# Attention tail of each tile (value product, residual, second norm, router, token copy) delayed by one or two iterations across all engines

A Trainium2 kernel in raw Bass, reviewed for correctness before it was run.

## The reference

~~~python
import numpy as np
import jax
import jax.numpy as jnp
def _softmax(x, axis=-1):
    return jax.nn.softmax(x, axis=axis)
def _gelu(x):
    return jax.nn.gelu(x, approximate=True)
def _silu(x):
    return jax.nn.silu(x)
def _sigmoid(x):
    return jax.nn.sigmoid(x)
def _layernorm(x, axis=-1, eps=1e-05):
    m = jnp.mean(x, axis=axis, keepdims=True)
    v = jnp.var(x, axis=axis, keepdims=True)
    return (x - m) / jnp.sqrt(v + eps)
def _scatter_add(tgt, idx, src, axis=0):
    return tgt.at[idx].add(src)
def _segment_sum(src, seg, n):
    return jax.ops.segment_sum(src, seg, n)
kernel_name = 'mk_audio_tower_d1_tok_audfeat512_r4_056e57'
def setup_inputs(seed: int=0):
    np.random.seed(seed)
    _w = jnp.asarray
    def _rec_inputs():
        import jax
        import jax.numpy as jnp
        _rk = jax.random.key(seed)
        x = -0.00190633 + 1.00279 * jax.random.normal(jax.random.fold_in(_rk, 1), (64, 64, 7), jnp.float32)
        return x
    x = _rec_inputs()
    def _L0_tok_setup():
        import jax, jax.numpy as jnp
        import numpy as np
        SIG_DEPTH = 4
        def _outer(a, b):
            return (a[:, :, None] * b[:, None, :]).reshape(a.shape[0], -1)
        key = jax.random.key(seed)
        k1, k2 = jax.random.split(key)
        B, L, Cin = (64, 64, 7)
        out_dim = 128
        C = Cin + 1
        sig_channels = sum((C ** k for k in range(1, SIG_DEPTH + 1)))
        inp = jax.random.normal(k1, (B, L, Cin), dtype=jnp.float32)
        W = jax.random.normal(k2, (out_dim, sig_channels), dtype=jnp.float32) * 0.02
        b = jnp.zeros((out_dim,), dtype=jnp.float32)
        return {'inp': inp, 'W': W, 'b': b}
    _L0_tok_all = _L0_tok_setup()
    _L0_tok_in = {k: v for k, v in _L0_tok_all.items() if k in ('W', 'b')}
    del _L0_tok_all
    def _L0_attn_setup():
        import jax, jax.numpy as jnp
        import numpy as np
        HEADS = 8
        DIM_HEAD = 64
        NEG_MAX = -jnp.finfo(jnp.float32).max
        def _sn_weight(W, u, sigma):
            v = jax.lax.stop_gradient(W @ u)
            v = v / jnp.linalg.norm(v)
            u2 = jax.lax.stop_gradient(W.T @ v)
            u2 = u2 / jnp.linalg.norm(u2)
            v = jax.lax.stop_gradient(v)
            u2 = jax.lax.stop_gradient(u2)
            sig = jnp.einsum('c,cd,d->', v, W, u2)
            return W / sig * sigma
        key = jax.random.key(seed)
        ks = jax.random.split(key, 5)
        dim, inner = (128, HEADS * DIM_HEAD)
        x = jax.random.normal(ks[0], (4, 512, dim), dtype=jnp.float32)
        w_qkv = 0.02 * jax.random.normal(ks[1], (3 * inner, dim), dtype=jnp.float32)
        u_qkv = jax.random.normal(ks[2], (dim,), dtype=jnp.float32)
        u_qkv = u_qkv / jnp.linalg.norm(u_qkv)
        w_out = 0.02 * jax.random.normal(ks[3], (dim, inner), dtype=jnp.float32)
        b_out = jnp.zeros((dim,), dtype=jnp.float32)
        u_out = jax.random.normal(ks[4], (inner,), dtype=jnp.float32)
        u_out = u_out / jnp.linalg.norm(u_out)
        sigma_qkv = jnp.array(1.0, dtype=jnp.float32)
        sigma_out = jnp.array(1.0, dtype=jnp.float32)
        temperature = jnp.log(jnp.array(DIM_HEAD ** (-0.5), dtype=jnp.float32))
        return {'x': x, 'w_qkv': w_qkv, 'u_qkv': u_qkv, 'sigma_qkv': sigma_qkv, 'w_out': w_out, 'b_out': b_out, 'u_out': u_out, 'sigma_out': sigma_out, 'temperature': temperature}
    _L0_attn_all = _L0_attn_setup()
    _L0_attn_in = {k: v for k, v in _L0_attn_all.items() if k in ('w_qkv', 'u_qkv', 'sigma_qkv', 'w_out', 'b_out', 'u_out', 'sigma_out', 'temperature')}
    del _L0_attn_all
    def _L0_ffn_setup():
        import jax, jax.numpy as jnp
        import numpy as np
        E = 8
        K = 1
        D = 128
        I = 512
        B, T = (2, 512)
        key = jax.random.key(seed)
        ks = jax.random.split(key, 7)
        s = 0.02
        x = jax.random.normal(ks[0], (B, T, D), jnp.float32)
        gate_w = jax.random.normal(ks[1], (E, D), jnp.float32) * s
        w1 = jax.random.normal(ks[2], (E, I, D), jnp.float32) * s
        w2 = jax.random.normal(ks[3], (E, D, I), jnp.float32) * s
        w3 = jax.random.normal(ks[4], (E, I, D), jnp.float32) * s
        sw1 = jax.random.normal(ks[5], (I, D), jnp.float32) * s
        sw2 = jax.random.normal(ks[6], (D, I), jnp.float32) * s
        return {'x': x, 'gate_w': gate_w, 'w1': w1, 'w2': w2, 'w3': w3, 'sw1': sw1, 'sw2': sw2}
    _L0_ffn_all = _L0_ffn_setup()
    _L0_ffn_in = {k: v for k, v in _L0_ffn_all.items() if k in ('gate_w', 'w1', 'w2', 'w3', 'sw1', 'sw2')}
    del _L0_ffn_all
    return {'x': x, 'L0_tok_W': _L0_tok_in['W'], 'L0_tok_b': _L0_tok_in['b'], 'L0_attn_w_qkv': _L0_attn_in['w_qkv'], 'L0_attn_u_qkv': _L0_attn_in['u_qkv'], 'L0_attn_sigma_qkv': _L0_attn_in['sigma_qkv'], 'L0_attn_w_out': _L0_attn_in['w_out'], 'L0_attn_b_out': _L0_attn_in['b_out'], 'L0_attn_u_out': _L0_attn_in['u_out'], 'L0_attn_sigma_out': _L0_attn_in['sigma_out'], 'L0_attn_temperature': _L0_attn_in['temperature'], 'L0_ffn_gate_w': _L0_ffn_in['gate_w'], 'L0_ffn_w1': _L0_ffn_in['w1'], 'L0_ffn_w2': _L0_ffn_in['w2'], 'L0_ffn_w3': _L0_ffn_in['w3'], 'L0_ffn_sw1': _L0_ffn_in['sw1'], 'L0_ffn_sw2': _L0_ffn_in['sw2']}
def reference(x, L0_tok_W, L0_tok_b, L0_attn_w_qkv, L0_attn_u_qkv, L0_attn_sigma_qkv, L0_attn_w_out, L0_attn_b_out, L0_attn_u_out, L0_attn_sigma_out, L0_attn_temperature, L0_ffn_gate_w, L0_ffn_w1, L0_ffn_w2, L0_ffn_w3, L0_ffn_sw1, L0_ffn_sw2):
    import jax
    import jax.numpy as jnp
    def _L0_tok_ref(inp, W, b):
        import jax, jax.numpy as jnp
        import numpy as np
        SIG_DEPTH = 4
        def _outer(a, b):
            return (a[:, :, None] * b[:, None, :]).reshape(a.shape[0], -1)
        B, L, Cin = inp.shape
        t = jnp.broadcast_to(jnp.linspace(0.0, 1.0, L, dtype=inp.dtype)[None, :, None], (B, L, 1))
        x = jnp.concatenate([t, inp], axis=-1)
        C = Cin + 1
        d = SIG_DEPTH
        dx = jnp.transpose(x[:, 1:] - x[:, :-1], (1, 0, 2))
        init = tuple((jnp.zeros((B, C ** (k + 1)), x.dtype) for k in range(d)))
        def step(levels, v):
            e = [v]
            for k in range(1, d):
                e.append(_outer(e[-1], v) / (k + 1))
            new = []
            for k in range(d):
                acc = levels[k] + e[k]
                for i in range(k):
                    acc = acc + _outer(levels[i], e[k - 1 - i])
                new.append(acc)
            sig = jnp.concatenate(new, axis=-1)
            return (tuple(new), sig)
        _, sigs = jax.lax.scan(step, init, dx)
        sigs = jnp.transpose(sigs, (1, 0, 2))
        return sigs @ W.T + b
    def _L0_attn_ref(x, w_qkv, u_qkv, sigma_qkv, w_out, b_out, u_out, sigma_out, temperature):
        import jax, jax.numpy as jnp
        import numpy as np
        HEADS = 8
        DIM_HEAD = 64
        NEG_MAX = -jnp.finfo(jnp.float32).max
        def _sn_weight(W, u, sigma):
            v = jax.lax.stop_gradient(W @ u)
            v = v / jnp.linalg.norm(v)
            u2 = jax.lax.stop_gradient(W.T @ v)
            u2 = u2 / jnp.linalg.norm(u2)
            v = jax.lax.stop_gradient(v)
            u2 = jax.lax.stop_gradient(u2)
            sig = jnp.einsum('c,cd,d->', v, W, u2)
            return W / sig * sigma
        b, n, _ = x.shape
        Wq = _sn_weight(w_qkv, u_qkv, sigma_qkv)
        qkv = x @ Wq.T
        q, k, v = jnp.split(qkv, 3, axis=-1)
        def heads(t):
            return t.reshape(b, n, HEADS, DIM_HEAD).transpose(0, 2, 1, 3)
        q, k, v = (heads(q), heads(k), heads(v))
        dots = jnp.einsum('bhid,bhjd->bhij', q, k) * jnp.exp(temperature)
        eye = jnp.eye(n, dtype=bool)
        dots = jnp.where(eye, NEG_MAX, dots)
        attn = jax.nn.softmax(dots, axis=-1)
        out = jnp.einsum('bhij,bhjd->bhid', attn, v)
        out = out.transpose(0, 2, 1, 3).reshape(b, n, HEADS * DIM_HEAD)
        Wo = _sn_weight(w_out, u_out, sigma_out)
        return out @ Wo.T + b_out
    def _L0_ffn_ref(x, gate_w, w1, w2, w3, sw1, sw2):
        import jax, jax.numpy as jnp
        import numpy as np
        E = 8
        K = 1
        D = 128
        I = 512
        B, T = (2, 512)
        xf = x.reshape(-1, D)
        logits = xf @ gate_w.T
        wts, idx = jax.lax.top_k(logits, K)
        wts = jax.nn.softmax(wts, axis=-1)
        comb = jnp.einsum('nke,nk->ne', jax.nn.one_hot(idx, E, dtype=xf.dtype), wts)
        h = jax.nn.silu(jnp.einsum('nd,eid->nei', xf, w1)) * jnp.einsum('nd,eid->nei', xf, w3)
        y = jnp.einsum('nei,edi->nd', h * comb[:, :, None], w2)
        y = y + jax.nn.gelu(xf @ sw1.T, approximate=False) @ sw2.T
        return y.reshape(x.shape)
    h = _L0_tok_ref(x, L0_tok_W, L0_tok_b)
    h = h + _L0_attn_ref(_layernorm(h, axis=-1), L0_attn_w_qkv, L0_attn_u_qkv, L0_attn_sigma_qkv, L0_attn_w_out, L0_attn_b_out, L0_attn_u_out, L0_attn_sigma_out, L0_attn_temperature)
    h = h + _L0_ffn_ref(_layernorm(h, axis=-1), L0_ffn_gate_w, L0_ffn_w1, L0_ffn_w2, L0_ffn_w3, L0_ffn_sw1, L0_ffn_sw2)
    return h
_drawn_inputs = setup_inputs
def setup_inputs(seed=0):
    import zlib
    import numpy as np
    out = dict(_drawn_inputs(seed))
    spreads = {'L0_tok_b': (0.0, 0.8), 'L0_attn_b_out': (0.0, 0.8)}
    factors = {'L0_attn_w_qkv': 4.773,
     'L0_attn_u_qkv': 8.0,
     'L0_attn_w_out': 4.83,
     'L0_attn_u_out': 8.0,
     'L0_ffn_gate_w': 8.0,
     'L0_ffn_w1': 8.0,
     'L0_ffn_w2': 8.0,
     'L0_ffn_w3': 8.0,
     'L0_ffn_sw1': 8.0,
     'L0_ffn_sw2': 8.0}
    for name, (base, spread) in spreads.items():
        noise = np.random.default_rng([zlib.crc32(name.encode()), seed]).standard_normal(out[name].shape)
        drawn = base * np.exp(spread * noise) if base else spread * noise
        out[name] = jnp.asarray(drawn.astype(out[name].dtype))
    for name, factor in factors.items():
        out[name] = (out[name] * factor).astype(out[name].dtype)
    return out
~~~

## The kernel before

This version passed the check below.

Parts that the change does not touch are left out, as marked.

~~~python
from contextlib import ExitStack
import concourse.bass as bass
from concourse import mybir
F32 = mybir.dt.float32
F32R = mybir.dt.float32r
BF16 = mybir.dt.bfloat16
I32 = mybir.dt.int32
U32 = mybir.dt.uint32
ALU = mybir.AluOpType
ACT = mybir.ActivationFunctionType
AX = mybir.AxisListType.X
P = 128
SEQS, LEN, CHANNELS = 64, 64, 8
TILES = SEQS * LEN // P
DIM = 128
HEADS, HEAD_DIM = 8, 64
PAIRS = HEADS // 2
INNER = HEADS * HEAD_DIM
EXPERTS, HIDDEN = 8, 512
HC = HIDDEN // P
SORTED = TILES + EXPERTS - 1
ROW = DIM + 1
C2 = CHANNELS * CHANNELS
C3 = C2 * CHANNELS
FEW = 1 + CHANNELS
LOW = FEW + C2
FEW_STEP = 16
STACKED = C2 + 2 * FEW_STEP + FEW
UC = C3 // P
EPS = 1e-5
NO_TOKEN = 1 << 20
SUM_BANKS = (3, 2, 4, 5)
E2_STEPS = (7, 9, 10, 11)
FIRST_GROUP_STEPS, SECOND_GROUP_STEPS = 13, 16
EXPERT_UNROLL = 8
GROUP = 4
GROUPS = TILES // GROUP
LAST, LAST_BUT_ONE = TILES - 1, TILES - 2
FILL = SORTED // 3
SMALL_STEPS, NORM_STEPS, ROUTE_STEPS = 20, 10, 21
SQUARED_STEP = 6
# ... lines 42 to 45 left out
def build(nc, x_next, x_prev, w_low, w_high, tok_b, wqkv, u_qkv, wout_t, wout, u_out, b_out,
          scalars, gate_t, w13_t, w2_t, sw1_t, sw2_t, square, mask_c, steps, out):
    with ExitStack() as ctx:
        def sb(name, shape, dt=F32):
            return ctx.enter_context(nc.sbuf_tensor(name, shape, dt))
        def sem(name):
            return ctx.enter_context(nc.semaphore(name))
        x2T_dram = nc.dram_tensor("x2_columns", [P, TILES * P], F32, kind="Internal").ap()
        sorted_rows = nc.dram_tensor("sorted_rows", [SORTED * P, ROW], F32, kind="Internal").ap()
# ... lines 55 to 196 left out
        B = [ctx.enter_context(nc.psum_tensor(f"bank{n}", [P, 512], F32)) for n in range(8)]
# ... lines 198 to 249 left out
        def _(sp):
# ... lines 251 to 278 left out
            def by_head(t):
                for hh in range(2):
                    sp.wait_ge(vo_sb, 2 * t + (hh + 1))
                    if hh == 0 and not is_tile(t, 0):
                        sp.wait_ge(att_psum, t)
                    for s in range(2):
                        sp.dma_start(xvp[hh * LEN:(hh + 1) * LEN, s, :, :],
                                     xvo[s * LEN:(s + 1) * LEN, hh, :, :]).then_inc(xv_moved, 16)
            def spill(t):
                sp.wait_ge(x2T_sb, t + 1)
# ... lines 289 to 298 left out
            load_group(1)
            with sp.Fori(2 * GROUP, TILES - 2) as t:
                by_head(t + 1)
                spill(t)
# ... lines 303 to 310 left out
            for g in range(GROUPS):
# ... lines 312 to 317 left out
                if g == GROUPS - 3:
                    sp.wait_ge(scattered, 16 * TILES)
                    for j in range(2):
                        sp.dma_start(rows[:, j, :], sorted_rows[j * P:(j + 1) * P, :]).then_inc(rows_in[j], 16)
            with sp.Fori(2, SORTED - 2, 2) as j:
                for k in range(2):
                    sp.wait_ge(rT_psum, j + (k - 1))
# ... lines 325 to 330 left out
        def _(pool):
            nc.gpsimd.memset(powers[:, 0:1], -0.5).then_inc(powers_set, 1)
            nc.gpsimd.memset(powers[:, 1:2], 0.5).then_inc(powers_set, 1)
            pool.wait_ge(powers_set, 2)
            nc.gpsimd.memset(low_tile[:], 0.0).then_inc(pads_zeroed, 1)
            nc.gpsimd.memset(fill[:, :, 0:DIM], 0.0)
            nc.gpsimd.memset(fill[:, :, DIM:ROW].bitcast(I32), NO_TOKEN).then_inc(filled, 1)
            G = nc.gpsimd
            def by3(t):
                return t[:].rearrange("p (o a c) -> p o a c", o=1, c=CHANNELS)
            def level3(s, first=False):
                if not first:
                    pool.wait_ge(s3_psum, s)
                G.tensor_tensor(by3(e3), spread(low[:, bass.ds(s, 1), 1 + CHANNELS:LOW], 3, [P, 1, C2, CHANNELS]),
                                spread(v[:, bass.ds(s, 1), :], 2, [P, 1, C2, CHANNELS]), ALU.mult) \
                    .then_inc(e3_ready, 1)
            def level3_rest(s, first=False):
                if not first:
                    pool.wait_ge(u4_sb, s)
                G.tensor_tensor(by3(g4), spread(g3[:, bass.ds(s, 1), :], 3, [P, 1, C2, CHANNELS]),
                                spread(vh[:, bass.ds(s, 1), :], 2, [P, 1, C2, CHANNELS]), ALU.mult) \
                    .then_inc(g4_ready, 1)
                pool.wait_ge(e3_hi, s + 1)
                G.tensor_tensor(e3l[:], e3[:], e3h[:].bitcast(F32), ALU.subtract).then_inc(e3_lo, 1)
            def add_channels(s):
                pool.wait_ge(z_sb, 2 * s + 2)
                G.tensor_tensor(z4[:], z[:, 0:4, :], z[:, 4:8, :], ALU.add).then_inc(tree, 1)
                pool.wait_ge(tree, 3 * s + 1)
                G.tensor_tensor(z4[:, 0:2, :], z4[:, 0:2, :], z4[:, 2:4, :], ALU.add).then_inc(tree, 1)
                pool.wait_ge(tree, 3 * s + 2)
                G.tensor_tensor(z1[:], z4[:, 0, :], z4[:, 1, :], ALU.add).then_inc(tree, 1)
            def root(n, done, t):
                pool.wait_ge(done, 3 * t + 3)
                G.tensor_tensor(rstd[:, n, 1:2], rstd[:, n, 0:1], powers[:, 0:1], ALU.pow) \
                    .then_inc(rooted[n], 1)
            def iteration(i, f, u, acc):
                if f:
                    level3(i + 3)
                if acc:
                    root(0, ln1, i + 1)
                if f:
                    level3_rest(i + 3)
                if u:
                    add_channels(i + 2)
                root(1, ln2, i)
            def remainder(out_, x_, hi):
                G.tensor_tensor(out_, x_, hi.bitcast(F32), ALU.subtract).then_inc(w_lo_pool, 1)
            pool.wait_ge(small, 5)
            per = 512 // C2
            for ts in (slice(0, per), slice(per, TILES)):
                shape = [P, ts.stop - ts.start, CHANNELS, CHANNELS]
                G.tensor_tensor(g3[:, ts, :].rearrange("p t (a c) -> p t a c", c=CHANNELS),
                                spread(t4[:, ts, :], 3, shape), spread(v3[:, ts, :], 2, shape), ALU.mult) \
                    .then_inc(g3_outer, 1)
            pool.wait_ge(small, FIRST_GROUP_STEPS)
            level3(0, True)
            level3_rest(0, True)
            pool.wait_ge(w_hi, UC)
            remainder(whigh[:, 1, UC - 1, :], whigh_in[:, UC - 1, :], whigh[:, 0, UC - 1, :])
            level3(1)
            level3_rest(1)
            pool.wait_ge(w_hi, UC + 1)
            lo_rows = slice(0, C2 + FEW)
            remainder(wlow[lo_rows, 1, :], wlow_in[lo_rows, 1, :], wlow[lo_rows, 1, :])
            pool.wait_ge(ld_w, 32)
            pool.wait_ge(ld_sn, 64)
            pool.wait_ge(s2_psum, 4)
            G.tensor_tensor(wu_terms[:, 0:3 * INNER].rearrange("p (c d) -> p c d", d=DIM), wqkv_sb,
                            spread(uq[:], 1, [P, 3 * INNER // P, DIM]), ALU.mult)
            G.tensor_tensor(wu_terms[:, 3 * INNER:], wout_sb, uo, ALU.mult).then_inc(wu_ready, 1)
            add_channels(0)
            level3(2)
            level3_rest(2)
            root(0, ln1, 0)
            pool.wait_ge(norm_step, SQUARED_STEP)
            G.tensor_tensor(fac[:, 2:4], fac[:, 2:4], powers[:, 1:2].to_broadcast([P, 2]), ALU.pow) \
                .then_inc(norm_root, 1)
            pool.wait_ge(small, SMALL_STEPS)
            add_channels(1)
            with pool.Fori(0, TILES - 3) as i:
                iteration(i, True, True, True)
            iteration(TILES - 3, False, True, True)
            iteration(TILES - 2, False, False, True)
            iteration(TILES - 1, False, False, False)
            nc.gpsimd.iota(x2[:, :, DIM:ROW].bitcast(I32), pattern=[[P, TILES], [1, 1]], base=0,
                           channel_multiplier=1).then_inc(ids_written, 1)
            pool.wait_ge(pos_ready, 1)
            pool.wait_ge(x2_kept, TILES)
            pool.wait_ge(ids_written, 1)
            for t in range(TILES):
                nc.gpsimd.indirect_dma_start(
                    out=sorted_rows[:, :], out_offset=bass.IndirectOffsetOnAxis(ap=pos[:, t:t + 1], axis=0),
                    in_=x2[:, t, :], in_offset=None).then_inc(scattered, 16)
            for g in range(GROUPS):
                pool.wait_ge(out_sent[g], 16)
            for j in range(SORTED):
                pool.wait_ge(y_done, j + 1)
                nc.gpsimd.indirect_dma_start(
                    out=out[:, :], out_offset=bass.IndirectOffsetOnAxis(ap=ids[:, j:j + 1], axis=0),
                    in_=y[:, j % 2, :], in_offset=None, bounds_check=TILES * P - 1, oob_is_err=False,
                    compute_op=ALU.add).then_inc(y_sent[j % 2], 16)
            pool.wait_ge(y_sent[0], 16 * ((SORTED + 1) // 2))
            pool.wait_ge(y_sent[1], 16 * (SORTED // 2))
        @block.scalar
        def _(a):
            A = nc.scalar
# ... lines 437 to 444 left out
            def low_features(s, first=False):
                if not first:
                    a.wait_ge(u4_psum, s)
                A.copy(low_tile[:, 0:3 * C2].rearrange("p (n a) -> p n a", n=3),
# ... lines 449 to 455 left out
            def x_hi(t):
                a.wait_ge(xT_psum, t + 1)
                A.copy(xTh[:], B[3][:, 2 * P:3 * P]).then_inc(xT_hi, 1)
                A.copy(xT[:], B[3][:, 2 * P:3 * P]).then_inc(xT_hi, 1)
            def x2_transposed(t, first=False):
                a.wait_ge(x2T_psum, t + 1)
                if not first:
                    a.wait_ge(x2T_sent, 16 * t)
                A.copy(x2t[:], B[4][:, 0:P]).then_inc(x2T_sb, 1)
            def keep_x2(t):
                a.wait_ge(x2_ready, t + 1)
                A.copy(x2[:, bass.ds(t, 1), 0:DIM].rearrange("p o d -> p (o d)"), x2n[:]).then_inc(x2_kept, 1)
            def iteration(i, f, acc, prev=True, second=False):
                for n in range(2):
                    a.wait_ge(g_psum, 2 * i + (n + 1))
                    A.activation(xqk[:, :, 4 * n:4 * n + 4, :],
                                 B[5 + n][:].rearrange("p (s h k) -> p s h k", s=2, h=4),
                                 ACT.Copy, scale=fac[:, 1:2]).then_inc(g_sb, 1)
                for n in range(2):
                    a.wait_ge(vo_psum, 2 * i + (n + 1))
                    if n == 0 and prev:
                        a.wait_ge(xv_moved, 64 * i)
                    A.copy(xvo[:, n, :, :].rearrange("p c d -> p (c d)"), B[7 - 2 * n][:]) \
                        .then_inc(vo_sb, 1)
                if is_tile(i, LAST):
                    x_group_hi(1, 1)
                if f:
                    low_features(i + 3)
                if prev:
                    keep_x2(i - 1)
                if f:
                    level3_hi(i + 3)
                a.wait_ge(shifted, i + 1)
                A.activation(prob[:], prob[:], ACT.Exp).then_inc(exp_done, 1)
                if acc:
                    x_hi(i + 1)
                if is_tile(i, LAST):
                    gelus(0, 0, range(HC - 1, HC))
                a.wait_ge(p_psum, i + 1)
                A.copy(pt[:].rearrange("k c s q -> k (c s q)"), B[6][:]).then_inc(pT_sb, 1)
                if prev:
                    x2_transposed(i - 1, second)
                if f:
                    features_hi(i + 3)
                if is_tile(i, LAST_BUT_ONE):
                    a.wait_ge(tree, 3 * TILES - 2)
                    gelus(0, 0, range(HC - 1))
                if is_tile(i, LAST):
                    gelus(1, 1, range(2))
                    a.wait_ge(up_psum, HC)
                    x_group_hi(2, 0)
# ... lines 507 to 525 left out
            low_features(2)
            x_hi(0)
            features_hi(2)
            a.wait_ge(norm_step, NORM_STEPS)
            a.wait_ge(small, SMALL_STEPS)
            a.wait_ge(fill_sent, 16 * (SORTED // FILL))
            iteration(0, True, True, False)
            a.wait_ge(ld_sw, 32)
            A.copy(sw1[:, 0, :], sw1_in).then_inc(sw_hi, 1)
            iteration(1, True, True, True, True)
            with a.Fori(2, TILES - 3) as i:
                iteration(i, True, True)
            iteration(TILES - 3, False, True)
            def x_group_hi(g, k):
                a.wait_ge(xg_loaded[k], (g - k) * 8 + 16)
                A.copy(xgh[k], xg_in[:, k, :]).then_inc(xg_hi, 1)
            def gelus(g, k, chunks=range(HC)):
                for c in chunks:
                    a.wait_ge(up_psum, g * HC + (c + 1))
                    A.activation(gelu[k][c], B[c][:], ACT.Gelu).then_inc(gelu_done, 1)
            a.wait_ge(y_psum, 2 * TILES)
            x_group_hi(0, 0)
            iteration(TILES - 2, False, True)
            iteration(TILES - 1, False, False)
            keep_x2(TILES - 1)
            x2_transposed(TILES - 1)
            a.wait_ge(att_psum, TILES)
            gelus(1, 1, range(2, HC))
            x_group_hi(3, 1)
            a.wait_ge(ld_w13, 16)
            with a.Fori(2, GROUPS - 3, 2) as g:
                for k in range(2):
                    a.wait_ge(down_psum, g + (k - 1))
                    gelus(g + k, k)
# ... lines 560 to 582 left out
            for j in range(3):
                silu(j + 1, (j + 1) % 2)
                rows_transposed(j + 2, j % 2)
                if j >= 1:
                    result(j - 1, (j - 1) % 2, False)
            with a.Fori(3, SORTED - 3, 2) as i:
                for k in range(2):
                    silu(i + (k + 1), k)
# ... lines 591 to 596 left out
        def _(d):
            V = nc.vector
# ... lines 599 to 660 left out
            def layer_norm(n, done, t, src, dst):
# ... lines 662 to 666 left out
                V.tensor_scalar(rstd[:, n, 0:1], meanvar[:, n, 1:2], EPS, None, ALU.add).then_inc(done, 1)
                def finish():
                    d.wait_ge(rooted[n], t + 1)
                    return V.tensor_scalar(dst, src, meanvar[:, n, 0:1], rstd[:, n, 1:2], ALU.subtract, ALU.mult)
                return finish
            def weigh(s, half, first=False):
                cs = slice(half * 4, half * 4 + 4)
                d.wait_ge(y_psum, 2 * s + (half + 1))
                if half == 0 and not first:
                    d.wait_ge(tree, 3 * s - 2)
                V.tensor_tensor(z[:, cs, :], B[1 + half][:].rearrange("p (c d) -> p c d", c=4),
# ... lines 678 to 698 left out
            def features_lo(s):
# ... lines 700 to 705 left out
                remainder(lowt[rows_, 1, :], B[3][rows_, 3 * P:], lowt[rows_, 1, :], u4_lo)
            def residual(t):
                d.wait_ge(att_psum, t + 1)
                d.wait_ge(h_biased, t + 1)
                V.scalar_tensor_tensor(tile_h(t), B[7][:, 0:DIM], fac[:, 6:7], tile_h(t), ALU.mult, ALU.add) \
                    .then_inc(h2_done, 1)
            def second_norm(t, first=False):
                if not first:
                    d.wait_ge(x2_kept, t)
                    d.wait_ge(x2T_psum, t)
                d.wait_ge(h2_done, t + 1)
                carry()
                finish = layer_norm(1, ln2, t, tile_h(t), x2n[:])
                return lambda: finish().then_inc(x2_ready, 1)
            def keep_logits(t):
                d.wait_ge(lg_psum, t + 1)
                V.tensor_copy(one(logits[:, bass.ds(t, 1), :]), B[4][:, P:P + EXPERTS]).then_inc(lg_sb, 1)
            def x_group_lo(g, k):
                d.wait_ge(xg_hi, g + 1)
                remainder(xgl[k], xg_in[:, k, :], xgh[k], xg_lo)
            def iteration(i, f, u, acc, prev=True):
                if is_tile(i, LAST_BUT_ONE):
                    x_group_lo(0, 0)
                if acc:
                    first_norm(i + 1)
                if is_tile(i, LAST):
                    x_group_lo(1, 1)
                d.wait_ge(s_psum, i + 1)
                sc = B[4][:].rearrange("p (c k) -> p c k", k=LEN)
                V.tensor_reduce(rowmax[:], sc, AX, ALU.max).then_inc(soft, 1)
                d.wait_ge(soft, i + 1)
                V.tensor_tensor(prob[:], sc, spread(rowmax[:], 2, [P, HEADS, LEN]), ALU.subtract) \
                    .then_inc(shifted, 1)
                if acc:
                    first_norm_finish(i + 1)
                d.wait_ge(exp_done, i + 1)
                V.reduce_sum(rinv[:, 0, :], prob[:], axis=AX).then_inc(summed, 1)
                d.wait_ge(summed, 2 * i + 1)
                V.reciprocal(rinv[:, 1, :], rinv[:, 0, :]).then_inc(summed, 1)
                d.wait_ge(summed, 2 * i + 2)
                V.tensor_tensor(prob[:], prob[:], spread(rinv[:, 1, :], 2, [P, HEADS, LEN]), ALU.mult) \
                    .then_inc(normalised, 1)
                if acc:
                    x_lo(i + 1)
                if u:
                    weigh(i + 2, 0)
                if f:
                    level4(i + 3)
                if prev:
                    keep_logits(i - 1)
                residual(i)
                if u:
                    weigh(i + 2, 1)
                finish = second_norm(i, not prev)
                if f:
                    features_lo(i + 3)
                finish()
            features_lo(0)
            after(rest_made)
            add_s2(1)
            assert n_small == SECOND_GROUP_STEPS
            add_s2(2)
            add_s2(3)
            assert n_small == SMALL_STEPS
            d.wait_ge(ld_c, 80)
            V.tensor_copy(ident_b[:], ident).then_inc(consts_cast, 1)
# ... lines 772 to 815 left out
            nstep(V.tensor_tensor(fac[:, 1:2], fac[:, 4:5], fac[:, 4:5], ALU.mult))
            nstep(V.tensor_tensor(fac[:, 1:2], fac[:, 1:2], fac[:, 0:1], ALU.mult))
            nstep(V.tensor_tensor(fac[:, 6:7], fac[:, 4:5], fac[:, 5:6], ALU.mult))
            assert n_norm == NORM_STEPS
            weigh(1, 1)
            features_lo(2)
            iteration(0, True, True, True, False)
            d.wait_ge(sw_hi, 1)
            remainder(sw1[:, 1, :], sw1_in, sw1[:, 0, :], sw_lo)
            with d.Fori(1, TILES - 3) as i:
                iteration(i, True, True, True)
            iteration(TILES - 3, False, True, True)
            iteration(TILES - 2, False, False, True)
            V.memset(zeros[:], 0.0)
            iteration(TILES - 1, False, False, False)
            keep_logits(TILES - 1)
            x_group_lo(2, 0)
            def add_shared(g, k):
                d.wait_ge(down_psum, g + 1)
                hg = h[:, bass.ds(g * GROUP, GROUP), :].rearrange("p t d -> p (t d)")
                V.tensor_tensor(hg, hg, B[5 + k][:], ALU.add).then_inc(added, 1)
            n_route = 0
            def rstep(ins):
                nonlocal n_route
                ins.then_inc(route, 1)
                n_route += 1
                d.wait_ge(route, n_route)
            te = [P, TILES, EXPERTS]
            d.wait_ge(lg_sb, TILES)
            rstep(V.tensor_reduce(best[:, 0, :], logits[:], AX, ALU.max))
            rstep(V.tensor_tensor(pick[:], logits[:], spread(best[:, 0, :], 2, te), ALU.is_equal))
# ... lines 847 to 852 left out
            rstep(V.tensor_tensor_scan(incl[:].rearrange("p e t -> p (e t)"),
                                       tot[:].rearrange("p e t -> p (e t)"), zeros[:], 0.0, ALU.add, ALU.add))
            last = incl[:, :, TILES - 1]
            start, count, ntiles, end_t, base = (rt[:, n, :] for n in range(5))
            V.memset(start[:, 0:1], 0.0)
            rstep(V.tensor_copy(start[:, 1:EXPERTS], last[:, 0:EXPERTS - 1]))
            rstep(V.tensor_tensor(count, last, start, ALU.subtract))
            rstep(V.tensor_tensor(over[:], spread(count, 2, [P, EXPERTS, TILES]),
                                  spread(tile_edges, 1, [P, EXPERTS, TILES]), ALU.is_gt))
# ... lines 862 to 878 left out
            assert n_route == ROUTE_STEPS
            with d.Fori(2, GROUPS - 3, 2) as g:
                for k in range(2):
                    x_group_lo(g + (k + 2), k)
# ... lines 883 to 923 left out
        def _(pe):
            T = nc.tensor
            def mm(out_, lhsT, rhs, start=True, stop=True):
                return T.matmul(out_, lhsT, rhs, start=start, stop=stop)
            def col(c, n=P):
                return slice(c * n, (c + 1) * n)
            def place(hd):
                return hd % 2 * PAIRS + hd // 2
            pe.wait_ge(ld_sq, 16)
            pe.wait_ge(small, 1)
            mm(B[1][:, 0:TILES * CHANNELS], before, v[:].rearrange("p t c -> p (t c)")).then_inc(s1_psum, 1)
            per = 512 // C2
            for n in range(TILES // per):
# ... lines 937 to 939 left out
            def weight_products(banks, left, right):
                for n in range(2):
                    rows_ = slice(n * HEAD_DIM, (n + 1) * HEAD_DIM)
                    for c in range(PAIRS):
                        last = mm(banks[n][:, col(c)], wqkv_sb[rows_, left + c, :], right[rows_, c, :])
                    last.then_inc(ww_psum, 1)
            def norm_columns():
                nq = 3 * INNER // P
                pe.wait_ge(norm_step, 1)
                pe.wait_ge(qkw_sb, 2)
                for c in range(nq):
                    mm(B[6][0:1, 0:DIM], wu[:, c:c + 1], wqkv_sb[:, c, :], c == 0, c == nq - 1)
                mm(B[7][0:1, :], wu[:, nq:nq + 1], wout_sb).then_inc(norm_mm, 1)
            def sum_level3(s):
                pe.wait_ge(e3_lo, s + 1)
                mm(B[0][:], before_r[:], e3h[:], True, False)
                mm(B[0][:], before_r[:], e3l[:], False, True).then_inc(s3_psum, 1)
            def features(s, read=True):
                pe.wait_ge(u4_sb, s + 1)
                for c in range(UC):
                    T.transpose(B[0][:, col(c)], u4[:, col(c)], ident)
                pe.wait_ge(low_ready, 2 * s + 2)
                if read:
                    pe.wait_ge(xT_lo, s - 1)
                T.transpose(B[3][:, 0:P], low_tile[:, 0:P], ident)
                T.transpose(B[3][:, 3 * P:], low_tile[:, P:], ident).then_inc(u4_psum, 1)
            def project(s, lo, hi, first=False):
                if lo == 0:
                    if not first:
                        pe.wait_ge(z_sb, 2 * s)
                    pe.wait_ge(u4_hi, 2 * s + 2)
                    pe.wait_ge(u4_lo, 3 * s + 3)
                for n in range(lo, hi):
                    half_, c = divmod(n, UC + 1)
                    if first:
                        pe.wait_ge(w_lo if c < UC - 1 else w_lo_pool, c + 1 if c < UC - 1 else c - UC + 2)
                    bank, cols = B[1 + half_][:], col(half_, 512)
                    if c < UC:
                        mm(bank, uth[:, c, :], whigh[:, 0, c, cols], c == 0, False)
                        mm(bank, uth[:, c, :], whigh[:, 1, c, cols], False, False)
                        mm(bank, utl[:, c, :], whigh[:, 0, c, cols], False, False)
                    else:
                        mm(bank, lowt[:, 0, :], wlow[:, 0, cols], False, False)
                        mm(bank, lowt[0:STACKED, 1, :], wlow[0:STACKED, 1, cols], False, True).then_inc(y_psum, 1)
            def accumulate(s):
                pe.wait_ge(tree, 3 * s + 3)
                mm(B[3][:, P:P + DIM], upto, z1[:]).then_inc(h_psum, 1)
            def x_columns(t):
                pe.wait_ge(xn_ready, t + 1)
                T.transpose(B[3][:, 2 * P:3 * P], xn[:], ident).then_inc(xT_psum, 1)
            def three(out_, lhs, rhs):
                mm(out_, lhs[0], rhs[0], True, False)
                mm(out_, lhs[0], rhs[1], False, False)
                return mm(out_, lhs[1], rhs[0], False, True)
            def x2_columns(t):
                pe.wait_ge(x2_ready, t + 1)
                T.transpose(B[4][:, 0:P], x2n[:], ident).then_inc(x2T_psum, 1)
            def router(t):
                pe.wait_ge(x2T_sb, t + 1)
                mm(B[4][:, P:P + EXPERTS], x2t[:], gateT[:]).then_inc(lg_psum, 1)
            def up(g, k, chunks=range(HC), first=False):
                pe.wait_ge(xg_lo, g + 1)
                for c in chunks:
                    if not first:
                        pe.wait_ge(gelu_done, g * HC + (c + 1 - HC))
                    three(B[c][:], [sw1[:, n, col(c)] for n in range(2)], (xgh[k], xgl[k])) \
                        .then_inc(up_psum, 1)
            def down(g, k, tiles=range(GROUP), first=False):
                pe.wait_ge(gelu_done, (g + 1) * HC)
                if not first:
                    pe.wait_ge(added, g - 1)
                for t in tiles:
                    for c in range(HC):
                        last = mm(B[5 + k][:, col(t)], gelu[k][c][:, col(t)], sw2[:, c, :],
                                  c == 0, c == HC - 1)
                if GROUP - 1 in tiles:
                    last.then_inc(down_psum, 1)
            def iteration(i, f, u, acc, prev=True):
                x = (xTh[:], xTl[:])
                pe.wait_ge(xT_hi, 2 * i + 2)
                if prev:
                    pe.wait_ge(vo_sb, 2 * i)
                for hd in range(HEADS):
                    by_head = B[5 + hd // 4][:].rearrange("p (s h k) -> p h s k", s=2, h=4)
                    last = mm(by_head[:, hd % 4, :, :], qkw[:, place(hd), :], xT[:])
                    if hd % 4 == 3:
                        last.then_inc(g_psum, 1)
                pe.wait_ge(xT_lo, i + 1)
                if prev:
                    pe.wait_ge(h2_done, i)
                three(B[7][:], x, [vow[:, n, 0:512] for n in range(2)]).then_inc(vo_psum, 1)
                pe.wait_ge(g_sb, 2 * i + 1)
                three(B[5][:], x, [vow[:, n, 512:] for n in range(2)]).then_inc(vo_psum, 1)
                if u:
                    project(i + 2, 0, 1)
                if acc:
                    accumulate(i + 1)
                pe.wait_ge(g_sb, 2 * i + 2)
                T.matmul(B[4][:], ident_b[:], mask[:], start=True, stop=False)
                for s in range(2):
                    last = mm(B[4][col(s, LEN), :], xT[:, col(s, LEN)],
                              xqk[:, s, :, :].rearrange("p h k -> p (h k)"), False, True)
                last.then_inc(s_psum, 1)
                if u:
                    project(i + 2, 1, 5)
                if is_tile(i, LAST_BUT_ONE):
                    pe.wait_ge(z_sb, 2 * TILES)
                    pe.wait_ge(sw_lo, 1)
                    up(0, 0, range(HC - 1), True)
                if is_tile(i, LAST):
                    up(0, 0, range(HC - 1, HC), True)
                    up(1, 1, range(HC - 1))
                if acc:
                    x_columns(i + 1)
                if u:
                    project(i + 2, 5, 8)
                pe.wait_ge(normalised, i + 1)
                for c in range(PAIRS):
                    last = T.transpose(B[6][:, col(c)], prob[:, 2 * c:2 * c + 2, :].rearrange("p h k -> p (h k)"),
                                       ident)
                last.then_inc(p_psum, 1)
                if prev:
                    x2_columns(i - 1)
                if u:
                    project(i + 2, 8, 9)
                if f:
                    sum_level3(i + 3)
                if is_tile(i, LAST):
                    down(0, 0, range(1), True)
                pe.wait_ge(vo_sb, 2 * i + 2)
                pe.wait_ge(xv_moved, 64 * i + 64)
                pe.wait_ge(pT_sb, i + 1)
                for c in range(PAIRS):
                    for s in range(2):
                        last = mm(B[7][col(s, LEN), 0:DIM], pt[:, c, s, :], xvp[:, s, c, :],
                                  c == 0, c == PAIRS - 1)
                last.then_inc(att_psum, 1)
                if prev:
                    router(i - 1)
                if is_tile(i, LAST):
                    down(0, 0, range(1, GROUP), True)
                if u:
                    project(i + 2, 9, 10)
                if f:
                    features(i + 3)
            pe.wait_ge(before_cast, 1)
            sum_level3(0)
            features(0, False)
            pe.wait_ge(ld_w, 32)
            weight_products(B[6:8], PAIRS, wqkv_sb[:, 0:PAIRS, :])
            for lo in (0, UC + 1, UC, 2 * UC + 1):
                if lo == UC + 1:
                    pe.wait_ge(small, SECOND_GROUP_STEPS)
                project(0, lo, lo + (UC if lo % (UC + 1) == 0 else 1), True)
            sum_level3(1)
            features(1, False)
            pe.wait_ge(small, SMALL_STEPS)
            weight_products((B[5], B[4]), 2 * PAIRS, woutT)
            project(1, 0, UC + 1)
            accumulate(0)
            norm_columns()
            sum_level3(2)
            project(1, UC + 1, 8)
            x_columns(0)
            pe.wait_ge(norm_step, 5)
            mm(B[6][:, 256:260], ones, nrm[:]).then_inc(norm_mm, 1)
            project(1, 8, 10)
            features(2)
            pe.wait_ge(consts_cast, 2)
            pe.wait_ge(ww_lo, 2)
            pe.wait_ge(norm_step, 6)
            iteration(0, True, True, True, False)
            with pe.Fori(1, TILES - 3) as i:
                iteration(i, True, True, True)
            iteration(TILES - 3, False, True, True)
            iteration(TILES - 2, False, False, True)
            iteration(TILES - 1, False, False, False)
            pe.wait_ge(lg_sb, TILES - 1)
            x2_columns(TILES - 1)
            up(1, 1, range(HC - 1, HC))
            router(TILES - 1)
            up(2, 0)
            pe.wait_ge(route, 5)
            mm(B[4][:, 0:TILES * EXPERTS], below, oh[:].rearrange("p t e -> p (t e)"))
            mm(B[7][:, 0:TILES * EXPERTS], ones, oh[:].rearrange("p t e -> p (t e)")).then_inc(rank_psum, 1)
            down(1, 1, first=True)
            with pe.Fori(2, GROUPS - 3, 2) as g:
                up(g + 1, 1)
                down(g, 0)
# ... lines 1129 to 1135 left out
            def rows_in_columns(j, k, first=False):
                pe.wait_ge(rows_in[k], (j - k) * 8 + 16)
                if not first:
                    pe.wait_ge(rT_lo, j - 1)
                T.transpose(B[7 * k][:, 0:P], rows[:, k, 0:DIM], ident).then_inc(rT_psum, 1)
            def expert_up(j, k, e, first=False):
                if not first:
                    pe.wait_ge(hid_done, j - 1)
                pe.wait_ge(rT_hi, 2 * j + 2)
                hi, lo, w3 = (w[:, bass.ds(e, 1), cols].rearrange("p o i -> p (o i)") for w, cols in
                              ((w1h, col(0, HIDDEN)), (w1l, col(0, HIDDEN)), (w13, col(1, HIDDEN))))
                mm(B[2 + 2 * k][:], rowsT[:, k, :], w3)
                pe.wait_ge(rT_lo, j + 1)
                three(B[1 + 2 * k][:], (rowsTh[:, k, :], rowsTl[:, k, :]), (hi, lo)).then_inc(eu_psum, 1)
            def hidden_in_columns(j, k, first=False):
                pe.wait_ge(hid_done, j + 1)
                if not first:
                    pe.wait_ge(hT_sb, j)
                for c in range(HC):
                    last = T.transpose(B[5][:, col(c)], hid[:, k, col(c)], ident)
                last.then_inc(hT_psum, 1)
            def expert_down(j, k, e, first=False):
                pe.wait_ge(hT_sb, j + 1)
                if not first:
                    pe.wait_ge(y_done, j)
                for c in range(HC):
                    last = mm(B[6][:, 0:DIM], hidT[:, k, c, :],
                              w2[:, bass.ds(e, 1), c, :].rearrange("p o d -> p (o d)"), c == 0, c == HC - 1)
                last.then_inc(ed_psum, 1)
            pe.wait_ge(pos_ready, 2)
            pe.wait_ge(added, GROUPS)
# ... lines 1167 to 1199 left out
_IN = ["x_next", "x_prev", "w_low", "w_high", "tok_b", "wqkv", "u_qkv", "wout_t", "wout", "u_out",
       "b_out", "scalars", "gate_t", "w13_t", "w2_t", "sw1_t", "sw2_t", "square", "mask_c", "steps"]
def kernel(x, L0_tok_W, L0_tok_b, L0_attn_w_qkv, L0_attn_u_qkv, L0_attn_sigma_qkv, L0_attn_w_out,
# ... lines 1203 to 1254 left out
    args = [nc.dram_tensor(k, arrays[k].shape, F32, kind="ExternalInput").ap() for k in _IN]
    out = nc.dram_tensor("out", (TILES * P, DIM), F32, kind="ExternalOutput").ap()
# ... lines 1257 to 1260 left out
~~~

## The change

The change deepens the software pipeline of the attention loop. The value product, residual and second layer norm of tile i-1 now run inside iteration i, and the router logits and the kept copy of the normalised row run two tiles behind. The tensor engine then no longer ends each iteration waiting for the probability transpose copy and the by-head DMA. New `older` flags peel the first trips, and the last tile's tail is drained after the loop.

~~~diff
--- before.py
+++ after.py
@@ -362,18 +362,19 @@
             def root(n, done, t):
                 pool.wait_ge(done, 3 * t + 3)
                 G.tensor_tensor(rstd[:, n, 1:2], rstd[:, n, 0:1], powers[:, 0:1], ALU.pow) \
                     .then_inc(rooted[n], 1)
-            def iteration(i, f, u, acc):
+            def iteration(i, f, u, acc, prev=True):
                 if f:
                     level3(i + 3)
                 if acc:
                     root(0, ln1, i + 1)
                 if f:
                     level3_rest(i + 3)
+                if prev:
+                    root(1, ln2, i - 1)
                 if u:
                     add_channels(i + 2)
-                root(1, ln2, i)
             def remainder(out_, x_, hi):
                 G.tensor_tensor(out_, x_, hi.bitcast(F32), ALU.subtract).then_inc(w_lo_pool, 1)
             pool.wait_ge(small, 5)
             per = 512 // C2
@@ -406,13 +407,15 @@
             G.tensor_tensor(fac[:, 2:4], fac[:, 2:4], powers[:, 1:2].to_broadcast([P, 2]), ALU.pow) \
                 .then_inc(norm_root, 1)
             pool.wait_ge(small, SMALL_STEPS)
             add_channels(1)
-            with pool.Fori(0, TILES - 3) as i:
+            iteration(0, True, True, True, False)
+            with pool.Fori(1, TILES - 3) as i:
                 iteration(i, True, True, True)
             iteration(TILES - 3, False, True, True)
             iteration(TILES - 2, False, False, True)
             iteration(TILES - 1, False, False, False)
+            root(1, ln2, TILES - 1)
             nc.gpsimd.iota(x2[:, :, DIM:ROW].bitcast(I32), pattern=[[P, TILES], [1, 1]], base=0,
                            channel_multiplier=1).then_inc(ids_written, 1)
             pool.wait_ge(pos_ready, 1)
             pool.wait_ge(x2_kept, TILES)
@@ -464,9 +467,9 @@
                 A.copy(x2t[:], B[4][:, 0:P]).then_inc(x2T_sb, 1)
             def keep_x2(t):
                 a.wait_ge(x2_ready, t + 1)
                 A.copy(x2[:, bass.ds(t, 1), 0:DIM].rearrange("p o d -> p (o d)"), x2n[:]).then_inc(x2_kept, 1)
-            def iteration(i, f, acc, prev=True, second=False):
+            def iteration(i, f, acc, prev=True, older=True):
                 for n in range(2):
                     a.wait_ge(g_psum, 2 * i + (n + 1))
                     A.activation(xqk[:, :, 4 * n:4 * n + 4, :],
                                  B[5 + n][:].rearrange("p (s h k) -> p s h k", s=2, h=4),
@@ -480,10 +483,10 @@
                 if is_tile(i, LAST):
                     x_group_hi(1, 1)
                 if f:
                     low_features(i + 3)
-                if prev:
-                    keep_x2(i - 1)
+                if prev and older:
+                    keep_x2(i - 2)
                 if f:
                     level3_hi(i + 3)
                 a.wait_ge(shifted, i + 1)
                 A.activation(prob[:], prob[:], ACT.Exp).then_inc(exp_done, 1)
@@ -493,9 +496,9 @@
                     gelus(0, 0, range(HC - 1, HC))
                 a.wait_ge(p_psum, i + 1)
                 A.copy(pt[:].rearrange("k c s q -> k (c s q)"), B[6][:]).then_inc(pT_sb, 1)
                 if prev:
-                    x2_transposed(i - 1, second)
+                    x2_transposed(i - 1, not older)
                 if f:
                     features_hi(i + 3)
                 if is_tile(i, LAST_BUT_ONE):
                     a.wait_ge(tree, 3 * TILES - 2)
@@ -531,9 +534,9 @@
             a.wait_ge(fill_sent, 16 * (SORTED // FILL))
             iteration(0, True, True, False)
             a.wait_ge(ld_sw, 32)
             A.copy(sw1[:, 0, :], sw1_in).then_inc(sw_hi, 1)
-            iteration(1, True, True, True, True)
+            iteration(1, True, True, True, False)
             with a.Fori(2, TILES - 3) as i:
                 iteration(i, True, True)
             iteration(TILES - 3, False, True)
             def x_group_hi(g, k):
@@ -546,8 +549,9 @@
             a.wait_ge(y_psum, 2 * TILES)
             x_group_hi(0, 0)
             iteration(TILES - 2, False, True)
             iteration(TILES - 1, False, False)
+            keep_x2(TILES - 2)
             keep_x2(TILES - 1)
             x2_transposed(TILES - 1)
             a.wait_ge(att_psum, TILES)
             gelus(1, 1, range(2, HC))
@@ -722,9 +726,11 @@
                 V.tensor_copy(one(logits[:, bass.ds(t, 1), :]), B[4][:, P:P + EXPERTS]).then_inc(lg_sb, 1)
             def x_group_lo(g, k):
                 d.wait_ge(xg_hi, g + 1)
                 remainder(xgl[k], xg_in[:, k, :], xgh[k], xg_lo)
-            def iteration(i, f, u, acc, prev=True):
+            def iteration(i, f, u, acc, prev=True, older=True):
+                if prev and older:
+                    keep_logits(i - 2)
                 if is_tile(i, LAST_BUT_ONE):
                     x_group_lo(0, 0)
                 if acc:
                     first_norm(i + 1)
@@ -744,23 +750,24 @@
                 V.reciprocal(rinv[:, 1, :], rinv[:, 0, :]).then_inc(summed, 1)
                 d.wait_ge(summed, 2 * i + 2)
                 V.tensor_tensor(prob[:], prob[:], spread(rinv[:, 1, :], 2, [P, HEADS, LEN]), ALU.mult) \
                     .then_inc(normalised, 1)
+                if prev:
+                    residual(i - 1)
                 if acc:
                     x_lo(i + 1)
+                if prev:
+                    finish = second_norm(i - 1, not older)
                 if u:
                     weigh(i + 2, 0)
                 if f:
                     level4(i + 3)
                 if prev:
-                    keep_logits(i - 1)
-                residual(i)
+                    finish()
                 if u:
                     weigh(i + 2, 1)
-                finish = second_norm(i, not prev)
                 if f:
                     features_lo(i + 3)
-                finish()
             features_lo(0)
             after(rest_made)
             add_s2(1)
             assert n_small == SECOND_GROUP_STEPS
@@ -821,14 +828,19 @@
             features_lo(2)
             iteration(0, True, True, True, False)
             d.wait_ge(sw_hi, 1)
             remainder(sw1[:, 1, :], sw1_in, sw1[:, 0, :], sw_lo)
-            with d.Fori(1, TILES - 3) as i:
+            iteration(1, True, True, True, True, False)
+            with d.Fori(2, TILES - 3) as i:
                 iteration(i, True, True, True)
             iteration(TILES - 3, False, True, True)
             iteration(TILES - 2, False, False, True)
             V.memset(zeros[:], 0.0)
             iteration(TILES - 1, False, False, False)
+            residual(TILES - 1)
+            finish = second_norm(TILES - 1)
+            finish()
+            keep_logits(TILES - 2)
             keep_logits(TILES - 1)
             x_group_lo(2, 0)
             def add_shared(g, k):
                 d.wait_ge(down_psum, g + 1)
@@ -1013,9 +1025,17 @@
                         last = mm(B[5 + k][:, col(t)], gelu[k][c][:, col(t)], sw2[:, c, :],
                                   c == 0, c == HC - 1)
                 if GROUP - 1 in tiles:
                     last.then_inc(down_psum, 1)
-            def iteration(i, f, u, acc, prev=True):
+            def values(t):
+                pe.wait_ge(xv_moved, 64 * t + 64)
+                pe.wait_ge(pT_sb, t + 1)
+                for c in range(PAIRS):
+                    for s in range(2):
+                        last = mm(B[7][col(s, LEN), 0:DIM], pt[:, c, s, :], xvp[:, s, c, :],
+                                  c == 0, c == PAIRS - 1)
+                last.then_inc(att_psum, 1)
+            def iteration(i, f, u, acc, prev=True, older=True):
                 x = (xTh[:], xTl[:])
                 pe.wait_ge(xT_hi, 2 * i + 2)
                 if prev:
                     pe.wait_ge(vo_sb, 2 * i)
@@ -1023,24 +1043,31 @@
                     by_head = B[5 + hd // 4][:].rearrange("p (s h k) -> p h s k", s=2, h=4)
                     last = mm(by_head[:, hd % 4, :, :], qkw[:, place(hd), :], xT[:])
                     if hd % 4 == 3:
                         last.then_inc(g_psum, 1)
+                if prev and older:
+                    router(i - 2)
                 pe.wait_ge(xT_lo, i + 1)
-                if prev:
-                    pe.wait_ge(h2_done, i)
+                if prev and older:
+                    pe.wait_ge(h2_done, i - 1)
                 three(B[7][:], x, [vow[:, n, 0:512] for n in range(2)]).then_inc(vo_psum, 1)
                 pe.wait_ge(g_sb, 2 * i + 1)
                 three(B[5][:], x, [vow[:, n, 512:] for n in range(2)]).then_inc(vo_psum, 1)
                 if u:
                     project(i + 2, 0, 1)
                 if acc:
                     accumulate(i + 1)
                 pe.wait_ge(g_sb, 2 * i + 2)
+                if prev and older:
+                    pe.wait_ge(lg_sb, i - 1)
                 T.matmul(B[4][:], ident_b[:], mask[:], start=True, stop=False)
                 for s in range(2):
                     last = mm(B[4][col(s, LEN), :], xT[:, col(s, LEN)],
                               xqk[:, s, :, :].rearrange("p h k -> p (h k)"), False, True)
                 last.then_inc(s_psum, 1)
+                pe.wait_ge(vo_sb, 2 * i + 1)
+                if prev:
+                    values(i - 1)
                 if u:
                     project(i + 2, 1, 5)
                 if is_tile(i, LAST_BUT_ONE):
                     pe.wait_ge(z_sb, 2 * TILES)
@@ -1057,30 +1084,23 @@
                 for c in range(PAIRS):
                     last = T.transpose(B[6][:, col(c)], prob[:, 2 * c:2 * c + 2, :].rearrange("p h k -> p (h k)"),
                                        ident)
                 last.then_inc(p_psum, 1)
-                if prev:
-                    x2_columns(i - 1)
                 if u:
                     project(i + 2, 8, 9)
                 if f:
                     sum_level3(i + 3)
                 if is_tile(i, LAST):
                     down(0, 0, range(1), True)
-                pe.wait_ge(vo_sb, 2 * i + 2)
-                pe.wait_ge(xv_moved, 64 * i + 64)
-                pe.wait_ge(pT_sb, i + 1)
-                for c in range(PAIRS):
-                    for s in range(2):
-                        last = mm(B[7][col(s, LEN), 0:DIM], pt[:, c, s, :], xvp[:, s, c, :],
-                                  c == 0, c == PAIRS - 1)
-                last.then_inc(att_psum, 1)
+                    pe.wait_ge(h2_done, TILES - 1)
+                    values(TILES - 1)
+                if u:
+                    project(i + 2, 9, 10)
                 if prev:
-                    router(i - 1)
+                    x2_columns(i - 1)
                 if is_tile(i, LAST):
                     down(0, 0, range(1, GROUP), True)
-                if u:
-                    project(i + 2, 9, 10)
+                    router(TILES - 2)
                 if f:
                     features(i + 3)
             pe.wait_ge(before_cast, 1)
             sum_level3(0)
@@ -1108,9 +1128,10 @@
             pe.wait_ge(consts_cast, 2)
             pe.wait_ge(ww_lo, 2)
             pe.wait_ge(norm_step, 6)
             iteration(0, True, True, True, False)
-            with pe.Fori(1, TILES - 3) as i:
+            iteration(1, True, True, True, True, False)
+            with pe.Fori(2, TILES - 3) as i:
                 iteration(i, True, True, True)
             iteration(TILES - 3, False, True, True)
             iteration(TILES - 2, False, False, True)
             iteration(TILES - 1, False, False, False)
~~~

## The check

The check is the build for the chip, then a run in the instruction-level simulator with its race detector on. The run must end, and the outputs must be finite and agree with the reference within bounds. The ways it can end:

A. it passes
B. a data race: two accesses to the same memory (SBUF, PSUM or DRAM) that nothing orders, a PSUM bank conflict among them
C. a semaphore race: a wait that different increments can meet, or an increment or clear that is not ordered with a wait and can change what the wait sees
D. deadlock or hang: instructions wait on each other for ever, whether the build finds the cycle, the simulator stops, or the run times out
E. NaN or inf turns up in an output or on the way
F. wrong values: finite, but they differ from the reference by more than the check allows
G. a read of memory that was never written or still holds another tile's data, or an access out of bounds
H. the build refuses the kernel: no space, an operand or instruction that the hardware rules do not allow, or a check of the builder such as low-precision accumulation
I. the chip stops the program with an error

## The review, before the run

**B[7].** `three(B[7][:], ...)` of tile i waits `h2_done >= i-1`, which is residual(i-2), the last reader. `values(i-1)` follows `pe.wait_ge(vo_sb, 2 * i + 1)`, so ScalarE has already copied the first half of vo(i). The last tile waits `h2_done >= TILES - 1` before `values(TILES - 1)`. Iteration 1 skips the wait, but `vo_sb >= 2` covers the only earlier reader. Safe.

**B[4].** router(i-2) waits `x2T_sb >= i-1`. The scores wait `lg_sb >= i-1`, which keep_logits(i-2) supplies at the top of the DVE iteration. x2_columns(i-1) follows `normalised >= i+1`, so the scores have been read. After the loop, `lg_sb >= TILES-1` precedes x2_columns(TILES-1). Safe.

**x2n, x2t, pt, xvp.**
- second_norm(i-1) waits `x2_kept >= i-1` and `x2T_psum >= i-1`. ScalarE runs keep_x2(i-2) before its exp.
- x2t is rewritten only after `x2T_psum >= i`, which follows router(i-2) on PE, and after `x2T_sent >= 16*(i-1)`.
- pt(i) is written after `p_psum >= i+1`, which follows values(i-1) in PE order.
- by_head(t) waits `att_psum >= t`. Safe.

**B[6].** PE writes heads 4 to 7 of g here, then the four `prob` transposes. ScalarE reads the transposes in `A.copy(pt[:]..., B[6][:]).then_inc(pT_sb, 1)`. The next g matmuls overwrite the bank, so PE must know `pT_sb >= i` before the g matmuls of tile i.

Before the change, the value product at the end of iteration i-1 waited for exactly that count. Now `pe.wait_ge(pT_sb, t + 1)` sits in `values(i-1)`, after the g matmuls, vo and scores of iteration i.

Taking i = 5, PE passes these waits between the transposes of tile 4 and the write of g(5) into B[6]:
- `e3_lo >= 8`: Pool, whose latest dependence on ScalarE is `e3_hi`, raised before exp(4).
- `x2_ready >= 4`: DVE finishing tile 3. The visible waits behind it reach ScalarE no later than exp(4) and x_hi(5).
- `u4_sb >= 8`, `low_ready >= 16`, `xT_lo >= 6`: the visible code places their ScalarE sources before the pt copy too.
- `xT_hi >= 12`: x_hi(5), which ScalarE issues before `a.wait_ge(p_psum, i + 1)` and the pt copy.
- `vo_sb >= 10`: the vo(4) copies, earlier still.

None comes after the pt(4) copy. Among the waits that would prove it are `x2T_sb >= 4` in router(3), `u4_hi >= 16` in project(7, 0, 1), and `pT_sb >= 5` in values(4). All three come after the g matmuls. The same hole exists from iteration 1 onward. Real timing probably lets the copy win, because PE first waits for DVE work, but no semaphore orders the pair. The Trainium skill's PSUM page requires different engines on one bank and quadrant to be kept apart. This place deserves the least trust.

**Deadlock.**
- DVE's keep_logits(i-2) needs only PE's early router, whose x2T copy belongs to ScalarE's previous iteration.
- Pool runs root(1, i-1) before add_channels(i+2), matching DVE's finish before the second weigh.
- In the last iteration, values(TILES-1) needs by_head(TILES-1). The visible SP loop issues by_head(t+1) before spill(t); the tail lines are hidden but probably keep that order.
- After the loop, keep_x2(TILES-2) releases second_norm(TILES-1). No cycle found.

**Counts.** rooted[1], x2_kept, lg_sb, h2_done and att_psum each reach 32. The last router and keep_logits calls cover tiles 30 and 31 once each.

**Numerics, shapes, build.** The arithmetic and operands are unchanged. The trip splits agree: SP keeps its own loops and Pool peels iteration 0, while PE, DVE and ScalarE peel iterations 0 and 1.

Chances: A 9%, B 79%, C 2%, D 6%, E 1%, F 1%, G 1%, H 1%, I 0%.
Forecast: B

## The result

The version failed with a data race.

~~~text
PsumBankConflict: PSUM bank conflict (core 0): PE WRITE(bank6) and the earlier Activation READ(bank6) both use PSUM bank 6, partitions 0-31, and nothing orders them: the earlier instruction is Activation instruction #39 and engine PE is only synchronized with Activation instructions through #38. Two engines may not access one 2048-byte PSUM bank within the same 32-partition quadrant at the same time, reads included and whether or not their bytes overlap (here partitions 0-127 on Activation and 0-127 on PE): the bank is one single-ported RAM per partition and the hardware does not arbitrate. On trn2 the NEFF runs to completion and NRT reports TRAINIUM_NC_ERROR_TYPE_PSUM_COLLISION (NRT_EXEC_COMPLETED_WITH_ERR, code 1004), a colliding read can return corrupted data and a colliding Activation or DVE write is mostly dropped; measured for every pairing of a PE write, an Activation read or write and a DVE read or write in one block, clean across quadrants and across banks. Order the two with a semaphore wait, or put them on different banks. (neuron-cc's scheduler fences such pairs, in a pass concourse does not run; Tile serializes the accesses to each PSUM bank.)
Prior Instruction I-724 : ACT TensorCopy wait:S[probT_psum]>=1 out=[dt.float32@pt_set:[[512, 128], [1, 512]]] in=[dt.float32@bank6_set:[[512, 128], [1, 512]]]  update:S[probT_sb]++1
Current Instruction I-2139 :  PE Matmult out=[dt.float32@bank6_set:[[512, 128], [256, 2], [1, 64]]] in=[dt.float32@xT_set:[[128, 128], [1, 128]], dt.float32@qkw_set+256:[[1024, 128], [1, 128]]] start_tensor_calc=True stop_tensor_calc=True tile_size=(128, 128) tile_position=(0, 0) 
  Fil
~~~

## The repair

A later version passed the same check. Against the failing version:

~~~diff
--- before.py
+++ after.py
@@ -1033,18 +1033,19 @@
                     for s in range(2):
                         last = mm(B[7][col(s, LEN), 0:DIM], pt[:, c, s, :], xvp[:, s, c, :],
                                   c == 0, c == PAIRS - 1)
                 last.then_inc(att_psum, 1)
             def iteration(i, f, u, acc, prev=True, older=True):
                 x = (xTh[:], xTl[:])
                 pe.wait_ge(xT_hi, 2 * i + 2)
                 if prev:
                     pe.wait_ge(vo_sb, 2 * i)
+                    pe.wait_ge(pT_sb, i)
                 for hd in range(HEADS):
                     by_head = B[5 + hd // 4][:].rearrange("p (s h k) -> p h s k", s=2, h=4)
                     last = mm(by_head[:, hd % 4, :, :], qkw[:, place(hd), :], xT[:])
                     if hd % 4 == 3:
                         last.then_inc(g_psum, 1)
                 if prev and older:
                     router(i - 2)
                 pe.wait_ge(xT_lo, i + 1)
                 if prev and older:
~~~

## Why

The fault is the reuse of PSUM bank 6 on PE. Two writers on PE and two readers on ScalarE share the bank in each trip:

- PE writes the g matmuls of heads 4 to 7 through `B[5 + hd // 4]`, and ScalarE copies them to `xqk`.
- PE then writes the transposes `T.transpose(B[6][:, col(c)], prob[...], ident)`, and ScalarE copies them with `A.copy(pt[:]..., B[6][:]).then_inc(pT_sb, 1)`.

The g matmuls of the next trip may begin on the bank only after that second copy is done.

Before the change, this order came from a wait that stood there for another purpose. At the end of each trip PE ran `pe.wait_ge(pT_sb, i + 1)` so that the value product could read `pt`. Every later PE instruction inherited the order, including the next trip's write to bank 6.

The change moves that wait into `values(t)`. In trip i, `values(i - 1)` stands after the g matmuls, the vo matmuls and the scores. The wait that released bank 6 now comes after the write that needs it.

The message can be counted out.

- The ACT instruction waits for `>=1` and copies bank 6 to `pt_set`. That is the `pt` copy of trip 0, which is peeled on ScalarE.
- The PE instruction reads `qkw_set+256` and writes bank 6 with steps 256 and 1 from offset 0. For hd = 4, `place(4)` is 0·4 + 2 = 2, and 2·128 = 256. `hd % 4` is 0, so the output offset is 0. It is the first g matmul into bank 6.
- Trip 0's g matmuls come before the trip 0 transposes in PE order, and trip 2's come after `values(0)`, which waits `pT_sb >= 1`. Only trip 1 remains.

Between the trip 0 transposes and this matmul, the PE waits are `e3_lo >= 4`, `u4_sb >= 4`, `low_ready >= 8`, `xT_lo >= 2`, `xT_hi >= 4` and `vo_sb >= 2`. The latest ScalarE instruction that the visible code ties to any of them is the second copy of `x_hi(1)`, which raises `xT_hi` to 4. In ScalarE order it stands directly before the `pt` copy. This fits the message: PE is synchronized through #38, and the copy is #39.

The repair adds one line, `pe.wait_ge(pT_sb, i)`, under `if prev:` ahead of the g matmuls. In trip i it requires the copies of trips 0 to i-1, so in trip 1 it requires exactly the copy named in the message. It cures the fault, because the bank is rewritten only after its reader has finished.

The line adds no cycle. The copy of trip i-1 waits for `p_psum >= i`, which PE raises in trip i-1, earlier in its own code. The diff has no other changed line, and the version passed, so the check found no second fault.

Some points stay open. The check stopped at the first conflict, so the failing version's output values are unknown. The message says the read came earlier and that nothing orders the pair; it does not show that the two overlapped. What the added wait costs in time is not shown.

## On a chip

It can do harm on a chip if PE reaches bank 6 while the copy is still pending or reading. The tool message and the Trainium skill's PSUM page say that an overlap of a PE write and a ScalarE read in one bank and quadrant raises error 1004 and can corrupt the read, and by the code a write that lands before the copy would replace the transposed probabilities. Whether the timing would ever bring the two together was not run.

## The review in hindsight

The review was right in both the letter and the place. The deciding step was to ask what had ordered bank 6 before the change: "Before the change, the value product at the end of iteration i-1 waited for exactly that count." It then listed every PE wait between the transposes and the next g matmuls and found that "None comes after the pt(4) copy." The condition it stated, "PE must know `pT_sb >= i` before the g matmuls of tile i", is the repair line.

One small gap remains. It worked the counts for i = 5 and only asserted that the hole exists "from iteration 1 onward". The check stopped at trip 1, whose list of waits is shorter, since `x2_columns` does not run in trip 0. The conclusion is the same there.

The other banks and buffers it called safe are consistent with the repaired version passing with no further change.

## What to carry to other kernels

When a wait moves to a later place in an engine's program, list everything that stood after the old place and before the new one, because all of it may have relied on the wait. A wait written for one operand (here `pt`) can also be the only thing that releases a PSUM bank. For each bank that is used twice in a trip, find the semaphore that its last reader raises, and check that the next writer waits for that count, or for a later one that follows from it, before its first write, across the loop's back edge and in the peeled trips.
